# A change to a kernel

A Trainium2 kernel in raw Bass. Each change is traced through the code before it is run; then its result is given, and at the end why.

## The inputs

The reference program's inputs, by name, type and shape:

~~~text
x: float32 [2, 512, 128]
ctx_768: float32 [2, 154, 96]
L0_attn_w_attn: float32 [128, 384]
L0_attn_w_proj: float32 [128, 128]
L0_attn_lambda_q1: float32 [4]
L0_attn_lambda_q2: float32 [4]
L0_attn_lambda_k1: float32 [4]
L0_attn_lambda_k2: float32 [4]
L0_attn_gamma: float32 [8]
L0_xattn_Wq: float32 [128, 1024]
L0_xattn_Wk: float32 [96, 1024]
L0_xattn_Wv: float32 [96, 1024]
L0_xattn_Wo: float32 [1024, 128]
L0_xattn_bo: float32 [128]
L0_ffn_Wr: float32 [128, 8]
L0_ffn_br: float32 [8]
L0_ffn_Wi: float32 [8, 128, 512]
L0_ffn_bi: float32 [8, 512]
L0_ffn_Wg: float32 [8, 128, 512]
L0_ffn_bg: float32 [8, 512]
L0_ffn_Wo: float32 [8, 512, 128]
L0_ffn_bo: float32 [8, 128]
L0_ffn_gamma: float32 [8, 128]
L0_ffn_beta: float32 [8, 128]
~~~

## The kernel

This version passes the check below. Parts that the changes do not touch are left out, as marked.

~~~python
from contextlib import ExitStack
import numpy as np
import concourse.bass as bass
from concourse import mybir
F32 = mybir.dt.float32
F32R = mybir.dt.float32r
BF16 = mybir.dt.bfloat16
I32 = mybir.dt.int32
ALU = mybir.AluOpType
ACT = mybir.ActivationFunctionType
AX = mybir.AxisListType
P = 128
NB, TB, D = 2, 512, 128
T = NB * TB
QT, NT = TB // P, T // P
HD = 4
SH = D // HD
GH = 4
NG = SH // GH
STEPS = NB * NG
# ... lines 21 to 27 left out
XH, XD, KC, DE = 16, 64, 154, 96
XCOLS = XH * KC
XT = -(-XCOLS // P)
XPAD = XT * P
HPC = 3
XCH = -(-XH // HPC)
FOLD_RING = [6, 7, 5, 4]
# ... lines 35 to 44 stand in the diff
V_GROUPS = -(-XT // 3)
NE, F = 8, 512
FT = F // P
MAX_SLOTS = [(3, (0, 1)), (3, (2, 3)), (0, (0, 1, 2, 3)), (2, (0, 1)), (2, (2, 3)), (1, (0, 1, 2, 3))]
ROWS_SLOT = 2
SLOTS = len(MAX_SLOTS)
SLOT_AT = {0: 0, 1: 1, 3: 2, 4: 3, 6: 4, 8: 5}
PAIRS = 8
# ... lines 53 to 55 left out
SCORE_UNITS = []
for _h in (0, 2):
    SCORE_UNITS += [(0, (_h,)), (1, (_h,)), (0, (_h + 1,)), (1, (_h + 1,)), (2, (_h, _h + 1))]
UNITS = len(SCORE_UNITS)
DIAGONAL_DONE = [SCORE_UNITS.index((0, (_h,))) + 1 for _h in range(GH)]
# ... lines 61 to 70 stand in the diff
for _i in range(-2, STEPS - 2):
# ... lines 72 to 77 stand in the diff
for _k in range(XT):
    _banks = [h // HPO for h in segments(_k)]
    OUTPUT_RUNS.append([(_banks.index(c), _banks.count(c), c) for c in sorted(set(_banks))])
OUTPUT_LAST = [max(k for k in range(XT) if c in [h // HPO for h in segments(k)]) for c in range(XOB)]
def decoder_layer(nc, A, out):
    ctx = ExitStack()
    with ctx:
        def sb(name, shape, dt=F32):
            return ctx.enter_context(nc.sbuf_tensor(name, shape, dt))
        def sem(name):
            return ctx.enter_context(nc.semaphore(name))
# ... lines 89 to 97 left out
        ident = cut(columns, 0, P)
# ... lines 99 to 110 left out
        x_tok = sb("x_tok", [P, NT, D])
        scaled_proj = sb("scaled_proj", [P, D])
        lam = sb("lam", [P, 8])
        small = sb("small", [P, 6, NT * XH])
# ... lines 115 to 147 left out
        wqT = sb("wqT", [P, XH // 2, D])
        attn = wqT[:, :, :].rearrange("p a b -> p (a b)").rearrange("p (s i c) -> p s i c", s=STEPS, i=QT)
# ... lines 150 to 152 left out
        turned = [outputs[:, T + TB * b:T + TB * (b + 1)] for b in range(NB)]
        attn_rms = outputs[:, 0:T].rearrange("p (n c) -> p n c", n=NT)
# ... lines 155 to 160 left out
        x1 = sb("x1", [P, NT, D])
# ... lines 162 to 166 left out
        x1T = sb("x1T", [P, 2, T], F32R)
# ... lines 168 to 182 left out
        xneg_rows = sb("xneg_rows", [32, NB, TB], BF16)
        rec = small[:, 5, 0:2 * XH].rearrange("p (n h) -> p n h", n=2)
        duo = [ctx.enter_context(nc.psum_tensor(f"duo{n}", [P, 2, TB], F32)) for n in range(2)]
        bank = [duo[n // 2][:, n % 2, :] for n in range(4)]
        bank += [ctx.enter_context(nc.psum_tensor(f"bank{n}", [P, TB], F32))[:, :] for n in range(4, 8)]
        scratch = nc.dram_tensor("scratch", [NB * D * COMBOS, 2, TB], BF16, kind="Internal").ap()
        S = {n: sem(n) for n in (
# ... lines 190 to 192 left out
            "xproj_taken", "final_ready", "head_inv_done", "head_scaled", "head_done", "qk_ready", "v_ready",
            "v_copied", "high_ready", "parts_ready", "kt_ready", "kt_copied", "fold_ready", "fold_high",
            "fold_low", "max_ready", "slot_free", "neg_high", "neg_low", "rows_ready", "rows_copied",
            "st_ready", "exp_done", "masked", "v_staged", "pv_done", "ot_copied", "otr_done", "head_taken",
            "vb_ready", "vb_copied", "attn_ready", "attnT_ready", "attnT_copied", "proj_ready", "x1_ready",
            "x1T_ready", "x1T_high", "x1T_low", "dve_step", "lam_exp", "lam_in", "xmax_ready", "xmax_taken",
            "xneg_done", "xrows_ready", "xrows_copied", "xst_ready", "xexp_done", "xpv_ready", "xnorm_done",
            "xtr_ready", "xtr_copied", "xproj_ready", "x2_ready", "x2T_ready", "x2T_high", "x2T_low",
# ... lines 201 to 207 stand in the diff
        w_loaded = [sem(f"w_loaded{n}") for n in range(2)]
        block = ctx.enter_context(nc.Block())
        def has(n):
            return 0 <= n < STEPS
        BODIES = range(-2, STEPS + 2)
        def turned_pair(i):
            return (i - 3) // 2 if i >= 3 and i % 2 else None
        def turn_home(i):
# ... lines 216 to 221 stand in the diff
            sp.dma_start(xT[:, 0:TB], A["xT"][:, 0:TB]).then_inc(S["loaded_x"], 16)
            sp.dma_start(xT[:, TB:T], A["xT"][:, TB:T]).then_inc(S["loaded_x1"], 16)
            sp.dma_start(ctx_pad[0:DE, :, P:P + KC], A["ctxT"]).then_inc(S["loaded_cross"], 16)
            sp.dma_start(wk, A["wk"]).then_inc(S["loaded_cross"], 16)
            rows = scratch.rearrange("(b p c) o t -> b o p c t", b=NB, c=COMBOS)
            sp.wait_ge(S["consts_ready"], 2)
            def write(b, o, first, step, n, source, done):
                sp.dma_start(rows[b, o][:, first:first + step * (n - 1) + 1:step, :],
                             source.unsqueeze(1).broadcast_to([P, n, TB])).then_inc(done, 16)
            for b in range(NB):
                for o, source in enumerate((zeros_b, ones_b)):
                    write(b, o, SHIFT_ROW, 1, SHIFT_ROWS, source, S["written0"])
            sp.dma_start(wqT[:, :, :], A["wqT"].rearrange("(a p) d -> p a d", p=P)).then_inc(S["loaded_wq"], 16)
            def write_parts(b):
                sp.wait_ge(S["parts_ready"], 4 * (b + 1))
                for o, table in enumerate((Q_ROWS, K_ROWS)):
# ... lines 238 to 253 left out
            sp.wait_ge(S["written0"], writes + 16 * 2 * NB)
# ... lines 255 to 257 left out
            for i in BODIES:
# ... lines 259 to 264 left out
                if has(i + 3):
                    if i > 0:
                        sp.wait_ge(S["st_ready"], UNITS * i)
# ... lines 268 to 275 left out
            sp.wait_ge(S["st_ready"], UNITS * STEPS)
# ... lines 277 to 290 left out
            sp.wait_ge(S["v_staged"], STEPS)
# ... lines 292 to 294 left out
            sp.wait_ge(S["xpv_ready"], NT * XOB)
# ... lines 296 to 302 left out
        def _(act):
# ... lines 304 to 310 left out
            for b in range(NB):
                act.wait_ge(S["v_ready"], b + 1)
                nc.scalar.copy(v_all[:, b * NG:(b + 1) * NG, :, :].rearrange("p g j d -> p j g d"),
                               bank[4 + b].rearrange("p (j g d) -> p j g d", j=QT, g=NG)).then_inc(S["v_copied"], 1)
            act.dma_start(x_tok[:, :, :], A["x"].rearrange("(n p) d -> p n d", p=P)).then_inc(S["loaded_tok"], 16)
            act.dma_start(wo[:, :, :], A["wo"].rearrange("(k p) d -> p k d", p=P)).then_inc(S["loaded_tok"], 16)
            act.dma_start(gamma_beta[:, :], A["gamma_beta"]).then_inc(S["loaded_tok"], 16)
            for n in range(XH // 2):
# ... lines 319 to 321 left out
                for half in range(2):
                    own = slice(XD * half, XD * (half + 1))
                    nc.scalar.copy(kT[own, 2 * n + half, :], bank[FOLD_RING[n % 4]][own, 0:NB * KC]).then_inc(S["kt_copied"], 1)
            act.wait_ge(S["lam_in"], 1)
            nc.scalar.activation(lam[:, 2:4], lam[:, 0:2], ACT.Exp).then_inc(S["lam_exp"], 1)
            for n in range(NB * XCH):
                b, c = divmod(n, XCH)
                to, w = fold_heads(0, b, c)
                act.wait_ge(S["fold_ready"], n + 1)
                nc.scalar.activation(to, bank[FOLD_RING[n % 4]][:, 0:w * KC].rearrange("p (h s) -> p h s", h=w), ACT.Copy,
                                     scale=0.125).then_inc(S["fold_high"], 1)
            def copy_cross_v(n):
                b, g = divmod(n, V_GROUPS)
# ... lines 335 to 354 stand in the diff
                    act.wait_ge(S["otr_done"], pair - 1)
                nc.scalar.copy(out_t[pair % 2][:, :], bank[6]).then_inc(S["ot_copied"], 1)
            for i in BODIES:
                pair = turned_pair(i)
                if has(i):
                    if i >= 2:
                        act.wait_ge(S["pv_done"], i - 1)
                    if pair is not None:
                        take_out(pair)
                    for u, (part, heads) in enumerate(SCORE_UNITS):
                        act.wait_ge(S["st_ready"], UNITS * i + u + 1)
                        source = bank[EXP_RING[(UNITS * i + u) % 3]]
                        if part < 2:
                            to = pr[i % 2][:, heads[0], TB * part:TB * (part + 1)]
                        else:
                            to = pr[i % 2][:, heads[0]:heads[0] + 2, 2 * TB:HEAD_COLS]
                            source = source.rearrange("p (h t) -> p h t", h=2)
                        nc.scalar.activation(to, source, ACT.Exp).then_inc(S["exp_done"], 1)
                        beside(i, u)
# ... lines 374 to 390 stand in the diff
                    act.wait_ge(S["xpv_ready"], QT * XOB * b)
                for k in range(XT):
                    act.wait_ge(S["xst_ready"], XT * b + k + 1)
                    nc.scalar.activation(xprobs[:, k, :], bank[SCORE_RING[(XT * b + k) % 3]],
                                         ACT.Exp).then_inc(S["xexp_done"], 1)
                    if b == 0 and k == TURN_AT:
                        copy_turned(1)
                    if b == 0 and k == X1T_AT:
                        copy_x1T(1)
                    if b == 1 and k == X2T_AT:
                        copy_x2T(0)
                for t in range(QT):
                    n = QT * b + t
                    for half in range(2):
                        act.wait_ge(S["xtr_ready"], 2 * n + half + 1)
                        nc.scalar.copy(xattnT[:, n % 2, 4 * half:4 * half + 4, :],
# ... lines 407 to 409 left out
            act.wait_ge(S["xpv_ready"], NT * XOB)
# ... lines 411 to 428 left out
            for half in range(2):
                act.wait_ge(S["coefT_ready"], half + 1)
                nc.scalar.copy(coefT[half], bank[6 + half][0:2 * NE, :]).then_inc(S["coefT_copied"], 1)
            to = out.rearrange("(n p) d -> p n d", p=P)
            for half in range(2):
                own = slice(half * QT, (half + 1) * QT)
                act.wait_ge(S["final_ready"], half + 1)
                act.dma_start(to[:, own, :], weighted[:, own, :]).then_inc(S["stored"], 16)
        @block.gpsimd
        def _(pool):
# ... lines 439 to 442 left out
            for n, (region, value) in enumerate(pads):
                nc.gpsimd.memset(region, value).then_inc(S["pads_ready"], 1)
                pool.wait_ge(S["pads_ready"], n + 1)
            for n, (region, value) in enumerate(((ones_b, 1.0), (zeros_b, 0.0))):
# ... lines 447 to 450 left out
            pool.wait_ge(S["v_copied"], NB)
            for i in range(STEPS):
                if i >= 2:
                    pool.wait_ge(S["pv_done"], i - 1)
                at = 16 * (i % 2)
                nc.gpsimd.tensor_copy(v_now[:, i % 2, :, :, at:at + 8],
                                      v_all[:, i, :, :].rearrange("p j (h d) -> p j h d", h=2)).then_inc(S["v_staged"], 1)
                for h in range(GH):
                    pool.wait_ge(S["exp_done"], UNITS * i + DIAGONAL_DONE[h])
# ... lines 460 to 465 stand in the diff
                if e >= 2:
                    pool.wait_ge(S["up_ready"], 4 * FT * (e - 1))
                for m in range(2):
# ... lines 469 to 473 left out
            def residual(e, half):
                n = 2 * e + half
                if half == 0:
                    pool.wait_ge(S[f"rows_loaded{e % 2}"], 16 * (e // 2 + 1))
                    nc.gpsimd.tensor_tensor(rows_e[:, e % 2, 1, :], rows_e[:, e % 2, 1, :], rows_e[:, e % 2, 1, :],
                                            ALU.add).then_inc(S["rows2_ready"], 1)
                    pool.wait_ge(S["rows2_ready"], e + 1)
                if n >= 2:
                    pool.wait_ge(S["down_taken"], n - 1)
                nc.gpsimd.tensor_tensor(xres[:, half, :].rearrange("p (n d) -> p n d", n=QT),
                                        x2d[:, half * QT:(half + 1) * QT, :],
                                        rows_e[:, e % 2, 1:2, :].broadcast_to([P, QT, D]),
                                        ALU.add).then_inc(S["xres_ready"], 1)
            def accumulate(e):
                pool.wait_ge(S["weighted_ready"], e + 1)
                for half in range(2):
# ... lines 490 to 492 left out
                    nc.gpsimd.tensor_tensor(acc[:, own, :], x2[:, own, :] if e == 0 else acc[:, own, :],
                                            weighted[:, own, :], ALU.add).then_inc(S["acc_done"], 1)
            split(0)
            pool.wait_ge(S["xst_ready"], NB * XT)
            pool.wait_ge(S["xpv_ready"], NT * XOB)
# ... lines 498 to 510 left out
        def _(dve):
            count = [0]
            def link(ins):
                count[0] += 1
                ins.then_inc(S["dve_step"], 1)
                dve.wait_ge(S["dve_step"], count[0])
            def rsqrt(y, v, tmp):
                link(nc.vector.tensor_scalar(tmp.bitcast(I32), v.bitcast(I32), 1, None, ALU.logical_shift_right))
                link(nc.vector.tensor_scalar(y.bitcast(I32), tmp.bitcast(I32), -1.0, float(0x5F3759DF),
                                             ALU.mult, ALU.add))
                for _ in range(3):
                    link(nc.vector.tensor_tensor(tmp, y, y, ALU.mult))
                    link(nc.vector.scalar_tensor_tensor(out=tmp, in0=tmp, scalar=-0.5, in1=v, op0=ALU.mult, op1=ALU.mult))
                    link(nc.vector.scalar_tensor_tensor(out=y, in0=tmp, scalar=1.5, in1=y, op0=ALU.add, op1=ALU.mult))
            def statistics(src, tiles, mv, stats):
                for t in range(tiles):
                    ins = nc.vector.bn_stats(stats[:, t, :], src[:, t, :])
                    if t == tiles - 1:
                        link(ins)
                for t in range(tiles):
                    ins = nc.vector.bn_aggr(mv[:, t, :], stats[:, t, :])
                    if t == tiles - 1:
                        link(ins)
            def layer_norm(dst, src, tiles):
                stats = small[:, 0, 0:6 * tiles].rearrange("p (n c) -> p n c", c=6)
                mv = small[:, 1, 0:2 * tiles].rearrange("p (n c) -> p n c", c=2)
                v, y, tmp = small[:, 2, 0:tiles], small[:, 3, 0:tiles], small[:, 4, 0:tiles]
                statistics(src, tiles, mv, stats)
                link(nc.vector.tensor_scalar(v, mv[:, :, 1], LN_EPS, None, ALU.add))
                rsqrt(y, v, tmp)
                for t in range(tiles):
                    ins = nc.vector.tensor_scalar(dst[:, t, :], src[:, t, :], mv[:, t, 0:1], y[:, t:t + 1],
                                                  ALU.subtract, ALU.mult)
                return ins
            nc.vector.memset(kT, 0.0).then_inc(S["zeroed"], 1)
            for b in range(NB):
                for o in range(2):
                    own = slice(b * TB, (b + 1) * TB)
                    n = 2 * b + o
                    dve.wait_ge(S["high_ready"], n + 1)
                    link(nc.vector.scalar_tensor_tensor(out=rest[:, o, :], in0=bank[n], scalar=[0.25, 1.0][o],
                                                        in1=parts[:, o, 0, own], op0=ALU.mult, op1=ALU.subtract))
# ... lines 553 to 557 left out
            nc.vector.tensor_scalar(bgh[:, :, :], bg, 0.5, None, ALU.mult).then_inc(S["bgh_ready"], 1)
            lv = lambdas
            link(nc.vector.tensor_tensor(small[:, 0, 0:8].rearrange("p (a d) -> p a d", a=2), lv[:, :, 0, :],
                                         lv[:, :, 1, :], ALU.mult))
            nc.vector.tensor_reduce(lam[:, 0:2], small[:, 0, 0:8].rearrange("p (a d) -> p a d", a=2), AX.X,
                                    ALU.add).then_inc(S["lam_in"], 1)
            link(nc.vector.tensor_scalar(scaled_proj[:, :], w_proj, gamma_col, 1.0 - LAMBDA_INIT,
                                         ALU.mult, ALU.mult))
# ... lines 566 to 579 left out
            def head_math(pair, home):
# ... lines 581 to 585 left out
                nc.vector.tensor_scalar(odd, odd, lam[:, 5:6], None, ALU.mult).then_inc(S["head_scaled"], 1)
                dve.wait_ge(S["head_scaled"], pair + 1)
                nc.vector.tensor_tensor(head_val[:, :, :], o[:, :, 0:8],
                                        head_inv[:, :].unsqueeze(2).broadcast_to([P, 2 * QT * GH, 8]),
                                        ALU.mult).then_inc(S["head_taken"], 1)
                val = head_val[:, :, :].rearrange("p (m two e) d -> p two e m d", two=2, e=2)
                dve.wait_ge(S["head_taken"], pair + 1)
                nc.vector.tensor_tensor(attn[:, 2 * pair:2 * pair + 2, :, :].rearrange("p s i (h d) -> p s (i h) d", h=2),
                                        val[:, 0], val[:, 1], ALU.add).then_inc(S["head_done"], 1)
# ... lines 595 to 599 left out
            def take_slot(i, n):
# ... lines 601 to 606 left out
                dve.wait_ge(S["max_ready"], SLOTS * s + n + 1)
# ... lines 608 to 613 left out
                nc.vector.tensor_reduce(neg_max[:, s % 2, heads[0]:heads[-1] + 1, qt], source, AX.X, ALU.max,
                                        negate=True).then_inc(S["slot_free"], 1)
            def body(i):
                pair = turned_pair(i)
                for u in range(UNITS):
                    if has(i + 2) and u in SLOT_AT:
                        take_slot(i, SLOT_AT[u])
                        if i == -2:
# ... lines 622 to 635 stand in the diff
                    s = i + 2
                    m = neg_max[:, s % 2, :, :]
                    dve.wait_ge(S["slot_free"], SLOTS * (s + 1))
                    nc.vector.tensor_copy(neg_maxb[:, s % 2, 0, :, :], m).then_inc(S["neg_high"], 1)
# ... lines 640 to 673 stand in the diff
                n, c = divmod(m, XCH)
                t = n % QT
                w = min(HPC, XH - HPC * c)
                ring = MAX_RING[n // QT]
                if m == QT * XCH:
                    dve.wait_ge(S["xrows_ready"], 1)
                dve.wait_ge(S["xmax_ready"], m + 1)
                nc.vector.tensor_reduce(xneg[:, t, HPC * c:HPC * c + w],
                                        bank[ring[m % QT_CHUNKS % len(ring)]][:, 0:w * KC].rearrange("p (h s) -> p h s", s=KC),
                                        AX.X, ALU.max, negate=True).then_inc(S["xmax_taken"], 1)
                if c == XCH - 1:
                    dve.wait_ge(S["xmax_taken"], m + 1)
                    link(nc.vector.tensor_copy(xnegb[:, t, 0, :], xneg[:, t, :]))
                    nc.vector.tensor_tensor(xnegb[:, t, 1, :], xneg[:, t, :], xnegb[:, t, 0, :],
# ... lines 688 to 696 stand in the diff
                ins = nc.vector.tensor_tensor(x1[:, t, :], x1[:, t, :], bo_bc, ALU.add)
            link(ins)
            low_part(1)
            for b in range(NB):
                for t in range(QT):
# ... lines 702 to 704 left out
                    for k in range(XT):
                        if k in OUTPUT_LAST:
                            c = OUTPUT_LAST.index(k)
                            w = min(HPO, XH - HPO * c)
                            own = slice(HPO * c, HPO * c + w)
# ... lines 710 to 712 left out
                            nc.vector.tensor_tensor(xattn[:, n % 2, :].rearrange("p (h d) -> p h d", h=XH)[:, own, :],
                                                    o[:, :, 0:64],
                                                    rec[:, n % 2, own].unsqueeze(2).broadcast_to([P, w, 64]),
                                                    ALU.mult).then_inc(S["xnorm_done"], 1)
# ... lines 717 to 720 left out
                nc.vector.tensor_tensor(x2[:, own, :], bank[b].rearrange("p (n d) -> p n d", n=QT),
                                        x1[:, own, :], ALU.add).then_inc(S["xproj_taken"], 1)
                dve.wait_ge(S["xproj_taken"], b + 1)
                layer_norm(x2[:, own, :], x2[:, own, :], QT).then_inc(S["x2_ready"], 1)
# ... lines 725 to 755 left out
            stats = small[:, 0, 0:6 * NT].rearrange("p (n c) -> p n c", c=6)
            mv = small[:, 1, 0:2 * NT].rearrange("p (n c) -> p n c", c=2)
            v, y, tmp = small[:, 2, 0:NT], small[:, 3, 0:NT], small[:, 4, 0:NT]
            def gated(e, half, f):
# ... lines 760 to 763 left out
                nc.vector.scalar_tensor_tensor(out=hidden[half][:, f, :], in0=gate[:, f, :], scalar=1.0,
                                               in1=gelu[:, f, :], op0=ALU.add, op1=ALU.mult).then_inc(S["hidden_done"], 1)
            def take(e, half):
# ... lines 767 to 771 left out
                nc.vector.tensor_tensor(r[:, own, :], bank[4 + half].rearrange("p (n d) -> p n d", n=QT),
                                        xres[:, half, :].rearrange("p (n d) -> p n d", n=QT),
                                        ALU.add).then_inc(S["down_taken"], 1)
# ... lines 775 to 779 left out
            def apply(e, own, done):
                link(nc.vector.tensor_tensor(row[:, 0, own], y[:, own], coef[:, own, NE + e], ALU.mult))
                nc.vector.scalar_tensor_tensor(out=coef[:, own, e], in0=mv[:, own, 0], scalar=-1.0, in1=row[:, 0, own],
                                               op0=ALU.mult, op1=ALU.mult).then_inc(S["coef_ready"], 1)
# ... lines 784 to 795 left out
            dve.wait_ge(S["xtr_ready"], 2 * NT)
            nc.vector.tensor_scalar(x2d, x2, 2.0, None, ALU.mult).then_inc(S["applied"], 1)
# ... lines 798 to 825 left out
            for half, own in enumerate(halves):
# ... lines 827 to 829 left out
                layer_norm(weighted[:, own, :], weighted[:, own, :], QT).then_inc(S["final_ready"], 1)
        @block.tensor
        def _(pe):
# ... lines 833 to 846 left out
            for n in range(XH // 2):
                if n >= 4:
                    pe.wait_ge(S["kt_copied"], 2 * (n - 3))
                elif n == 2:
                    pe.wait_ge(S["v_copied"], NB)
# ... lines 852 to 855 left out
            def fold_chunk(n):
# ... lines 857 to 859 left out
                for m, h in enumerate(range(XH)[FOLD_HEADS[c]]):
                    ins = nc.tensor.matmul(bank[FOLD_RING[n % 4]][:, m * KC:(m + 1) * KC],
                                           wqT[:, h // 2, :], kT[:, h, b * KC:(b + 1) * KC],
                                           start=True, stop=True)
                ins.then_inc(S["fold_ready"], 1)
            for n in range(NB * XCH - len(FOLD_AT)):
# ... lines 866 to 868 left out
            pe.wait_ge(S["parts_ready"], 8)
            pe.wait_ge(S["v_copied"], NB)
            pe.wait_ge(S["pads_ready"], 10)
# ... lines 872 to 878 stand in the diff
                qt, heads = MAX_SLOTS[n]
                home, w = duo[g % 2], (qt + 1) * P
                if n == 0:
                    pe.wait_ge(stack_loaded[b], 16 * (s // 4 + 1))
                    pe.wait_ge(alone_loaded[b], 16 * GH * (s // 4 + 1))
                two_before_taken(g)
                each = TB // w if qt < 2 else 1
                for m, h in enumerate(heads):
                    to, at = home[:, m // each, :], w * (m % each)
                    nc.tensor.matmul(to[:, at:at + w], stacks[:, b, 0, qt * P:(qt + 1) * P], k_alone[b][:, h, 0:w],
                                     start=(at == 0), stop=False, skip_group_check=True)
                for m in range(len(heads) // each):
                    to = home[:, m, 0:each * w].rearrange("p (h t) -> p h t", h=each)[:, :, qt * P:w]
                    ins = nc.tensor.matmul(to, identb[:, :], maskb[:, :].unsqueeze(1).broadcast_to([P, each, P]),
# ... lines 893 to 901 left out
            def score_unit(i, u):
# ... lines 903 to 905 left out
                if u == 0 and i == 0:
                    pe.wait_ge(S["fold_low"], NB * XCH)
                n = UNITS * i + u
                part, heads = SCORE_UNITS[u]
                if n >= 3:
                    pe.wait_ge(S["exp_done"], n - 2)
                to = bank[EXP_RING[n % 3]]
                for m, h in enumerate(heads):
                    for j, t, k, col in EXP_PARTS[part]:
                        at = col + m * TB // 2
# ... lines 916 to 919 left out
            def values(s, blocks):
                pe.wait_ge(S["masked"], GH * (s + 1))
                pe.wait_ge(S["exp_done"], UNITS * (s + 1))
                pe.wait_ge(S["v_staged"], s + 1)
                if s % 2 == 0 and s:
                    pe.wait_ge(S["ot_copied"], s // 2)
                for n in blocks:
                    j, t, k, col = VALUE_BLOCKS[n]
                    for h in range(GH):
                        ins = nc.tensor.matmul(bank[6][32 * h:32 * h + 32, t * P:(t + k) * P], v_now[:, s % 2, j, h // 2, :],
                                               pr[s % 2][:, h, col:col + k * P], start=(n == 0 and s % 2 == 0),
                                               stop=(n == len(VALUE_BLOCKS) - 1), skip_group_check=True)
                if n == len(VALUE_BLOCKS) - 1:
                    ins.then_inc(S["pv_done"], 1)
            def turn_pair(i, pair):
# ... lines 935 to 937 left out
                elif i < STEPS:
                    pe.wait_ge(S["rows_copied"], STEPS)
# ... lines 940 to 943 left out
            def body(i):
                pair = turned_pair(i)
                for u in range(UNITS):
                    if has(i + 2) and u in SLOT_AT:
                        max_slot(i, SLOT_AT[u])
                        if i == -2:
                            fold_chunk(FOLD_AT[SLOT_AT[u]])
                    if i == STEPS - 2 and SLOT_AT.get(u) == ROWS_SLOT:
                        pe.wait_ge(S["slot_free"], SLOTS * STEPS)
                        turn_rows(STEPS - 1, bank[3])
                    if has(i):
                        score_unit(i, u)
                    if pair is not None and u == TURN_TICK:
                        turn_pair(i, pair)
                    if has(i - 1) and u in VALUE_TICKS:
                        values(i - 1, VALUE_TICKS[u])
                    beside(i, u)
            def cross_value_group(n):
                b, g = divmod(n, V_GROUPS)
# ... lines 963 to 971 stand in the diff
                        at = max(P + k * P - KC * h, 0)
                        h = min(h, XH - 1)
                        ins = nc.tensor.matmul(to[:, 130 * m + 65 * s:130 * m + 65 * s + 65],
                                               ctx_pad[:, b, at:at + P],
                                               wv[:, h, :], start=True, stop=True)
                ins.then_inc(S["vb_ready"], 1)
            def turn_outputs(b):
# ... lines 979 to 997 stand in the diff
                w = min(HPC, XH - HPC * c) * KC
                ring = MAX_RING[n // QT]
                if m % QT_CHUNKS >= len(ring):
# ... lines 1001 to 1040 stand in the diff
                    pe.wait_ge(S["xrows_copied"], n // QT + 1)
                for half in range(2):
                    pe.wait_ge(S["xnorm_done"], XOB * (n + 1))
# ... lines 1044 to 1047 left out
                    for k in range(4):
                        ins = nc.tensor.transpose(bank[6 + half][:, k * P:(k + 1) * P],
                                                  xattn[:, n % 2, (4 * half + k) * P:(4 * half + k + 1) * P], ident)
                    ins.then_inc(S["xtr_ready"], 1)
            def cross_projection(n):
                pe.wait_ge(S["xtr_copied"], 2 * n + 2)
                to = bank[n // QT]
                for k in range(XH // 2):
                    ins = nc.tensor.matmul(to[:, (n % QT) * D:(n % QT + 1) * D], xattnT[:, n % 2, k, :], wo[:, k, :],
# ... lines 1057 to 1063 left out
            for b in range(NB):
                for k in range(XT):
                    m = XT * b + k
                    if k == 0:
                        pe.wait_ge(S["xrows_copied"], b + 1)
                        pe.wait_ge(S["x1T_low"], b + 1)
                        if b:
                            pe.wait_ge(S["xnorm_done"], QT * XOB * b)
                        else:
                            pe.wait_ge(S["exp_done"], UNITS * STEPS)
                    if m >= 3:
                        pe.wait_ge(S["xexp_done"], m - 2)
                    to = bank[SCORE_RING[m % 3]]
# ... lines 1077 to 1091 left out
                if b == 0:
                    pe.wait_ge(S["vb_copied"], NB * V_GROUPS)
                    pe.wait_ge(S["x1T_low"], NB)
                pe.wait_ge(S["xexp_done"], XT * (b + 1))
                for t in range(QT):
                    n = QT * b + t
                    started, done = [], OUTPUT_LAST
                    for k in range(XT):
                        for first, heads, c in OUTPUT_RUNS[k]:
                            if c not in started and n:
                                pe.wait_ge(S["xnorm_done"], XOB * (n - 1) + c + 1)
                            at = 65 * (segments(k)[first] % HPO)
# ... lines 1104 to 1120 left out
            def up(e, half):
# ... lines 1122 to 1124 left out
                for f in range(FT):
                    cols = slice(f * P, (f + 1) * P)
                    n = (2 * e + half) * FT + f
                    for m in range(2):
                        to = bank[2 * (f % 2) + m]
# ... lines 1130 to 1151 left out
            pe.wait_ge(S["xnorm_done"], NT * XOB)
            pe.wait_ge(S["x2T_low"], 1)
            for e in range(NE):
# ... lines 1155 to 1157 left out
                else:
                    turn_x2(1)
                    pe.wait_ge(S["x2T_copied"], NB)
                    pe.wait_ge(S["xnorm_done"], NT * XOB)
# ... lines 1162 to 1165 left out
                    pe.wait_ge(S["x2T_low"], NB)
# ... lines 1167 to 1218 left out
~~~

## The check

Each version is built for the chip and then run in the instruction-level simulator with its race detector on. The run must end, and the outputs must be finite and agree with the reference within bounds. A version can fail by a data race, a semaphore race, a deadlock, NaN or inf, wrong values, a read of memory that it has not written, or a refusal by the build. The simulator fills memory that was never written with NaN and refuses most reads of bytes that still belong to an earlier tile.

## Change 1, to the kernel above

~~~diff
--- before.py
+++ after.py
@@ -35,10 +35,11 @@
 FOLD_HEADS = [slice(HPC * c, min(HPC * (c + 1), XH)) for c in range(XCH)]
 HPO = 7
 XOB = -(-XH // HPO)
-MAX_RING, SCORE_RING = [[3, 4, 2], [1, 2]], [2, 3, 4]
-NORM_BANK = [2, 5]
+MAX_RING, SCORE_RING = [[1, 2], [1, 2]], [2, 3, 4]
+NORM_BANK = 5
+ROWS_BANK = [5, 7]
 VALUE_MAX = [3, 6, 9, 12, 15, 18]
-TURN_AT, PROJ_AT, X1T_AT = 4, 6, 15
+TURN_AT, PROJ_AT, X1T_AT = 9, 12, 19
 X2T_AT = 14
 XTR_AT, XPROJ_AT = 6, 13
 QT_CHUNKS = QT * XCH
@@ -61,10 +62,12 @@
 EXP_RING = [4, 5, 7]
 HEAD_COLS = 10 * P
 FOLD_AT = {n: NB * XCH - SLOTS + n for n in range(SLOTS)}
-V_AT = [{2: 0, 5: 1, 8: 2}, {5: 3, 7: 4, 9: 5}]
-MAX_TICK = 4
-MAX_EARLY = UNITS - MAX_TICK
-V_BESIDE_MAX = {MAX_EARLY + 1 + 2 * n: 6 + n for n in range(NB * V_GROUPS - 6)}
+ROOTS_BODY, NORM_TICK = 10, 9
+NORM_BODIES = {11: 0, 12: 1, 13: 2}
+V_AT = {STEPS - 2: {3: 0, 5: 1, 7: 2, 9: 3}, STEPS - 1: {1: 4, 3: 5, 6: 6, 8: 7},
+        STEPS: {0: 8, 3: 9, 5: 10, 8: 11}, STEPS + 1: {1: 12, 2: 13}}
+CHUNK_TICKS = [(STEPS - 2, u) for u in range(3, UNITS)] + [(STEPS - 1, u) for u in range(UNITS)] + [(STEPS, u) for u in range(7)]
+CHUNK_AT = {at: m for m, at in enumerate(CHUNK_TICKS)}
 VALUE_BLOCKS = sorted((j, t, k, TB * part + col) for part, blocks in enumerate(EXP_PARTS) for j, t, k, col in blocks)
 TURN_SLOT = sum(1 for t in SLOT_AT if t < TURN_TICK)
 RING = []
@@ -72,6 +75,8 @@
     RING += [("max", SLOTS * (_i + 2) + n) for n in range(SLOTS)]
     if _i >= 3 and _i % 2:
         RING.insert(len(RING) - SLOTS + TURN_SLOT, ("turn", (_i - 3) // 2))
+    if _i in NORM_BODIES:
+        RING.append(("norm", NORM_BODIES[_i]))
 def segments(k):
     return [h for h in range(XH) if h * KC < (k + 1) * P and (h + 1) * KC > k * P]
 OUTPUT_RUNS = []
@@ -201,7 +206,7 @@
             "x2T_copied", "split_done", "up_ready", "gelu_done", "tanh_done", "hidden_done", "down_ready",
             "down_taken", "logits_ready", "gate_exp_in", "gate_exp", "xres_ready", "weighted_ready", "acc_done",
             "applied", "coef_ready", "coefT_ready", "coefT_copied", "corr_ready", "stored", "bgh_ready",
-            "rows2_ready")}
+            "rows2_ready", "squared", "roots_ready", "proj_added")}
         alone_loaded = [sem(f"alone_loaded{n}") for n in range(4)]
         stack_loaded = [sem(f"stack_loaded{n}") for n in range(4)]
         shift_loaded = [sem(f"shift_loaded{n}") for n in range(4)]
@@ -216,6 +221,16 @@
             if i < STEPS - 2:
                 return duo[RING.index(("turn", turned_pair(i))) % 2][:, 0, :]
             return bank[3] if i < STEPS else bank[7]
+        def attn_flat(b):
+            return wqT[:, :, :].rearrange("p a b -> p (a b)")[:, b * TB:(b + 1) * TB]
+        def scale_heads(engine, b, t):
+            roots = small[:, 3, 0:NG * QT * 2].rearrange("p (s i h) -> p s i h", s=NG, i=QT)
+            return engine.tensor_tensor(
+                attn_rms[:, b * QT + t, :].rearrange("p (g h d) -> p g h d", g=NG, h=2),
+                attn[:, b * NG:(b + 1) * NG, t, :].rearrange("p g (h d) -> p g h d", h=2),
+                roots[:, :, t, :].unsqueeze(3).broadcast_to([P, NG, 2, 8]), ALU.mult)
+        def norm_home(n, b):
+            return bank[NORM_BANK] if b else duo[RING.index(("norm", n)) % 2][:, 0, :]
         @block.sync
         def _(sp):
             sp.dma_start(w_attn, A["w_attn"]).then_inc(S["loaded_x"], 16)
@@ -335,20 +350,20 @@
                 w = min(3, XT - 3 * g)
                 act.wait_ge(S["vb_ready"], n + 1)
                 nc.scalar.copy(vblock[:, b, 3 * g:3 * g + w, :],
-                               bank[n % 2][:, 0:130 * w].rearrange("p (k c) -> p k c", k=w)).then_inc(S["vb_copied"], 1)
+                               bank[0][:, 0:130 * w].rearrange("p (k c) -> p k c", k=w)).then_inc(S["vb_copied"], 1)
             def copy_turned(b):
                 act.wait_ge(S["attnT_ready"], b + 1)
-                nc.scalar.copy(turned[b], bank[NORM_BANK[b]]).then_inc(S["attnT_copied"], 1)
+                nc.scalar.copy(turned[b], norm_home(0, b)).then_inc(S["attnT_copied"], 1)
             def copy_x1T(b):
                 act.wait_ge(S["x1T_ready"], b + 1)
-                nc.scalar.copy(x1T[:, 0, b * TB:(b + 1) * TB], bank[NORM_BANK[b]]).then_inc(S["x1T_high"], 1)
+                nc.scalar.copy(x1T[:, 0, b * TB:(b + 1) * TB], norm_home(2, b)).then_inc(S["x1T_high"], 1)
             def beside(i, u):
-                if i >= STEPS - 2:
-                    n = V_AT[i - STEPS + 2].get(u)
-                    if n is not None:
-                        copy_cross_v(n)
-                    if (i, u) == (STEPS - 1, 1):
-                        copy_turned(0)
+                if (i, u) == (12, 0):
+                    copy_turned(0)
+                if (i, u) == (14, 0):
+                    copy_x1T(0)
+                if i in V_AT and u in V_AT[i]:
+                    copy_cross_v(V_AT[i][u])
             def take_out(pair):
                 act.wait_ge(S["pv_done"], 2 * pair + 2)
                 if pair >= 2:
@@ -374,17 +389,15 @@
                 else:
                     if pair is not None:
                         take_out(pair)
-                    if i == STEPS:
-                        copy_x1T(0)
+                    for u in range(UNITS):
+                        beside(i, u)
             def copy_max_rows(b):
                 act.wait_ge(S["xrows_ready"], b + 1)
-                nc.scalar.copy(xneg_rows[:, b, :], bank[7][0:32, 0:TB // 2].bitcast(BF16)).then_inc(S["xrows_copied"], 1)
+                nc.scalar.copy(xneg_rows[:, b, :], bank[ROWS_BANK[b]][0:32, 0:TB // 2].bitcast(BF16)).then_inc(S["xrows_copied"], 1)
             def copy_x2T(b):
                 act.wait_ge(S["x2T_ready"], b + 1)
                 nc.scalar.copy(x2T[:, b * TB:(b + 1) * TB], bank[6 + b]).then_inc(S["x2T_copied"], 1)
                 nc.scalar.copy(x2Tr[:, 0, b * TB:(b + 1) * TB], bank[6 + b]).then_inc(S["x2T_high"], 1)
-            for n in V_BESIDE_MAX.values():
-                copy_cross_v(n)
             for b in range(NB):
                 copy_max_rows(b)
                 if b:
@@ -460,6 +473,14 @@
                     blocks = pr[i % 2][:, h, 0:TB].rearrange("p (j t) -> p j t", j=QT)
                     nc.gpsimd.affine_select(out=blocks, in_=blocks, compare_op=ALU.is_ge, fill=0.0, base=0,
                                             pattern=[[0, QT], [1, P]], channel_multiplier=-1).then_inc(S["masked"], 1)
+                if i == ROOTS_BODY - 1:
+                    pool.wait_ge(S["head_done"], NG // 2)
+                    nc.gpsimd.tensor_tensor(turned[0], attn_flat(0), attn_flat(0), ALU.mult).then_inc(S["squared"], 1)
+                if i == ROOTS_BODY:
+                    pool.wait_ge(S["roots_ready"], 1)
+                    for t in range(QT):
+                        ins = scale_heads(nc.gpsimd, 0, t)
+                    ins.then_inc(S["attn_ready"], 1)
             def split(e):
                 n = e % 2
                 pool.wait_ge(w_loaded[n], 16 * (e // 2 + 1))
@@ -622,14 +643,14 @@
                             fold_low(FOLD_AT[SLOT_AT[u]])
                     if i == STEPS - 2 and SLOT_AT.get(u) == ROWS_SLOT:
                         copy_rows(STEPS - 1, bank[3])
-                    if (i, u) == (STEPS - 2, 3):
-                        head_rms(0)
-                    if (i, u) == (STEPS - 1, 3):
+                    if (i, u) == (ROOTS_BODY, 5):
+                        head_roots(0)
+                    if (i, u) == (13, 2):
                         first_norm(0)
-                    if (i, u) == (STEPS, 2):
+                    if (i, u) == (14, 1):
                         low_part(0)
-                    if i == STEPS and u >= MAX_TICK:
-                        take_maximum(u - MAX_TICK)
+                    if (i, u) in CHUNK_AT:
+                        take_maximum(CHUNK_AT[i, u])
                     if pair is not None and u == TURN_TICK:
                         head_math(pair, turn_home(i))
                 if has(i + 2):
@@ -640,34 +661,35 @@
                     dve.wait_ge(S["neg_high"], s + 1)
                     nc.vector.tensor_tensor(neg_maxb[:, s % 2, 1, :, :], m, neg_maxb[:, s % 2, 0, :, :],
                                             ALU.subtract).then_inc(S["neg_low"], 1)
-            def head_rms(b):
-                dve.wait_ge(S["head_done"], NG // 2 * (b + 1))
+            def head_roots(b):
                 heads = NG * QT * 2
-                own = slice(b * NG, (b + 1) * NG)
                 ms, v, y, tmp = (small[:, n, 0:heads] for n in (1, 2, 3, 4))
-                flat = wqT[:, :, :].rearrange("p a b -> p (a b)")[:, b * TB:(b + 1) * TB]
-                link(nc.vector.tensor_tensor(turned[b], flat, flat, ALU.mult))
+                if b:
+                    dve.wait_ge(S["head_done"], NG // 2 * (b + 1))
+                    link(nc.vector.tensor_tensor(turned[b], attn_flat(b), attn_flat(b), ALU.mult))
+                else:
+                    dve.wait_ge(S["squared"], 1)
                 link(nc.vector.tensor_reduce(ms, turned[b].rearrange("p (n d) -> p n d", d=8), AX.X, ALU.add))
                 link(nc.vector.tensor_scalar(v, ms, 0.125, RMS_EPS, ALU.mult, ALU.add))
                 rsqrt(y, v, tmp)
-                roots = y.rearrange("p (s i h) -> p s i h", s=NG, i=QT)
-                for t in range(QT):
-                    ins = nc.vector.tensor_tensor(
-                        attn_rms[:, b * QT + t, :].rearrange("p (g h d) -> p g h d", g=NG, h=2),
-                        attn[:, own, t, :].rearrange("p g (h d) -> p g h d", h=2),
-                        roots[:, :, t, :].unsqueeze(3).broadcast_to([P, NG, 2, 8]), ALU.mult)
-                ins.then_inc(S["attn_ready"], 1)
+                if b:
+                    for t in range(QT):
+                        ins = scale_heads(nc.vector, b, t)
+                    ins.then_inc(S["attn_ready"], 1)
+                else:
+                    nc.vector.tensor_copy(lam[:, 6:7], lam[:, 5:6]).then_inc(S["roots_ready"], 1)
             def first_norm(b):
                 own = slice(b * QT, (b + 1) * QT)
                 if b == 0:
                     dve.wait_ge(S["loaded_tok"], 48)
                 dve.wait_ge(S["proj_ready"], b + 1)
-                link(nc.vector.tensor_tensor(x1[:, own, :], bank[NORM_BANK[b]].rearrange("p (n d) -> p n d", n=QT),
-                                             x_tok[:, own, :], ALU.add))
+                nc.vector.tensor_tensor(x1[:, own, :], norm_home(1, b).rearrange("p (n d) -> p n d", n=QT),
+                                        x_tok[:, own, :], ALU.add).then_inc(S["proj_added"], 1)
+                dve.wait_ge(S["proj_added"], b + 1)
                 layer_norm(x1[:, own, :], x1[:, own, :], QT).then_inc(S["x1_ready"], 1)
             def low_part(b):
                 dve.wait_ge(S["x1T_high"], b + 1)
-                nc.vector.tensor_tensor(x1T[:, 1, b * TB:(b + 1) * TB], bank[NORM_BANK[b]],
+                nc.vector.tensor_tensor(x1T[:, 1, b * TB:(b + 1) * TB], norm_home(2, b),
                                         x1T[:, 0, b * TB:(b + 1) * TB].bitcast(F32),
                                         ALU.subtract).then_inc(S["x1T_low"], 1)
             def take_maximum(m):
@@ -688,9 +710,7 @@
                                             ALU.subtract).then_inc(S["xneg_done"], 1)
             for i in BODIES:
                 body(i)
-            for m in range(MAX_EARLY, QT_CHUNKS):
-                take_maximum(m)
-            head_rms(1)
+            head_roots(1)
             first_norm(1)
             dve.wait_ge(S["x1T_ready"], NB)
             for t in range(NT):
@@ -872,7 +892,10 @@
             def two_before_taken(g):
                 if g >= 2:
                     kind, n = RING[g - 2]
-                    pe.wait_ge(S["slot_free"] if kind == "max" else S["head_taken"], n + 1)
+                    if kind == "norm":
+                        pe.wait_ge([S["attnT_copied"], S["proj_added"], S["x1T_low"]][n], 1)
+                    else:
+                        pe.wait_ge(S["slot_free"] if kind == "max" else S["head_taken"], n + 1)
             def max_slot(i, n):
                 s = i + 2
                 g, b = RING.index(("max", SLOTS * s + n)), s % 4
@@ -963,9 +986,10 @@
                 if n == 0:
                     pe.wait_ge(S["loaded_wv"], 16)
                     pe.wait_ge(S["slot_free"], SLOTS * STEPS)
-                if n >= 2:
-                    pe.wait_ge(S["vb_copied"], n - 1)
-                to = bank[n % 2]
+                    pe.wait_ge(S["x1T_low"], 1)
+                else:
+                    pe.wait_ge(S["vb_copied"], n)
+                to = bank[0]
                 for m, k in enumerate(range(3 * g, min(3 * g + 3, XT))):
                     for s in range(2):
                         h = segments(k)[0] + s
@@ -979,19 +1003,25 @@
                 pe.wait_ge(S["attn_ready"], b + 1)
                 if b:
                     pe.wait_ge(S["exp_done"], UNITS * STEPS)
+                else:
+                    two_before_taken(RING.index(("norm", 0)))
                 for t in range(QT):
-                    ins = nc.tensor.transpose(bank[NORM_BANK[b]][:, t * P:(t + 1) * P], attn_rms[:, b * QT + t, :], ident)
+                    ins = nc.tensor.transpose(norm_home(0, b)[:, t * P:(t + 1) * P], attn_rms[:, b * QT + t, :], ident)
                 ins.then_inc(S["attnT_ready"], 1)
             def project(b):
                 pe.wait_ge(S["attnT_copied"], b + 1)
+                if b == 0:
+                    two_before_taken(RING.index(("norm", 1)))
                 for t in range(QT):
-                    ins = nc.tensor.matmul(bank[NORM_BANK[b]][:, t * D:(t + 1) * D], turned[b][:, t * P:(t + 1) * P],
+                    ins = nc.tensor.matmul(norm_home(1, b)[:, t * D:(t + 1) * D], turned[b][:, t * P:(t + 1) * P],
                                            scaled_proj[:, :], start=True, stop=True)
                 ins.then_inc(S["proj_ready"], 1)
             def turn_x1(b):
                 pe.wait_ge(S["x1_ready"], b + 1)
+                if b == 0:
+                    two_before_taken(RING.index(("norm", 2)))
                 for t in range(QT):
-                    ins = nc.tensor.transpose(bank[NORM_BANK[b]][:, t * P:(t + 1) * P], x1[:, b * QT + t, :], ident)
+                    ins = nc.tensor.transpose(norm_home(2, b)[:, t * P:(t + 1) * P], x1[:, b * QT + t, :], ident)
                 ins.then_inc(S["x1T_ready"], 1)
             def max_chunk(m):
                 n, c = divmod(m, XCH)
@@ -1001,40 +1031,35 @@
                     pe.wait_ge(S["xmax_taken"], m - len(ring) + 1)
                 elif m == QT_CHUNKS:
                     pe.wait_ge(S["xmax_taken"], m)
-                elif m == 0:
-                    pe.wait_ge(S["exp_done"], UNITS * STEPS)
+                else:
+                    pe.wait_ge(S["slot_free"], SLOTS * STEPS)
                     pe.wait_ge(S["x1T_low"], 1)
                 nc.tensor.matmul(bank[ring[m % QT_CHUNKS % len(ring)]][:, 0:w], x1T[:, 0, n * P:(n + 1) * P],
                                  fold[:, 0, n // QT, HPC * KC * c:HPC * KC * c + w],
                                  start=True, stop=True).then_inc(S["xmax_ready"], 1)
-            def beside(i, u):
-                if i == STEPS - 1 and u == 1:
-                    turn_outputs(0)
-                if i == STEPS - 1 and u == 3:
-                    project(0)
-                if i in (STEPS - 2, STEPS - 1) and u in V_AT[i - STEPS + 2]:
-                    cross_value_group(V_AT[i - STEPS + 2][u])
-                if i == STEPS and u == 1:
-                    turn_x1(0)
-                if i == STEPS and u >= MAX_TICK:
-                    max_chunk(u - MAX_TICK)
-            for i in BODIES:
-                body(i)
             def max_rows_of(b):
                 pe.wait_ge(S["xneg_done"], QT * (b + 1))
                 if b == 0:
-                    pe.wait_ge(S["head_taken"], PAIRS)
+                    pe.wait_ge(S["exp_done"], UNITS * STEPS)
                 else:
                     pe.wait_ge(S["xtr_copied"], 2 * QT)
                 for t in range(QT):
-                    ins = nc.tensor.transpose(bank[7][0:32, t * P // 2:(t + 1) * P // 2].bitcast(BF16),
+                    ins = nc.tensor.transpose(bank[ROWS_BANK[b]][0:32, t * P // 2:(t + 1) * P // 2].bitcast(BF16),
                                               xnegb[:, t, :, :].rearrange("p a h -> p (a h)"), identb[:, :])
                 ins.then_inc(S["xrows_ready"], 1)
-            for m in range(MAX_EARLY, QT_CHUNKS):
-                max_chunk(m)
-                if m in V_BESIDE_MAX:
-                    cross_value_group(V_BESIDE_MAX[m])
-            max_rows_of(0)
+            def beside(i, u):
+                if i in NORM_BODIES and u == NORM_TICK:
+                    (turn_outputs, project, turn_x1)[NORM_BODIES[i]](0)
+                if i in V_AT and u in V_AT[i]:
+                    cross_value_group(V_AT[i][u])
+                if (i, u) in CHUNK_AT:
+                    max_chunk(CHUNK_AT[i, u])
+                if (i, u) == (STEPS + 1, 0):
+                    max_rows_of(0)
+            for i in BODIES:
+                body(i)
+            for i in BODIES:
+                body(i)
             pe.wait_ge(S["ind_loaded"], 16)
             def cross_transposes(n):
                 if n % QT == 0:
~~~

### Trace

1. The diff, hunk by hunk.
 - Constants: `MAX_RING` becomes banks 1 and 2 for both halves, `NORM_BANK` becomes 5, `ROWS_BANK = [5, 7]`, and the later ticks `TURN_AT`, `PROJ_AT`, `X1T_AT` move.
 - Tables: `ROOTS_BODY`, `NORM_BODIES`, a new `V_AT`, and `CHUNK_AT` over (body, tick).
 - `RING`: one ("norm", n) entry at the end of bodies 11, 12, 13.
 - Semaphores `squared`, `roots_ready`, `proj_added` are new.
 - Helpers `attn_flat`, `scale_heads`, `norm_home`.
 - ACT: cross V is read from bank 0 only; `copy_turned(0)` at (12,0), `copy_x1T(0)` at (14,0); row copies read `ROWS_BANK`.
 - Pool: squares `attn_flat(0)` after step 9, scales heads after step 10.
 - DVE: `head_roots` replaces `head_rms`, `first_norm(0)` at (13,2), `low_part(0)` at (14,1), chunks by `CHUNK_AT`.
 - PE: `two_before_taken` learns "norm", V groups use bank 0, norm stages take ring homes, `max_rows_of(0)` moves to (17,0), and the body loop is re-placed after `beside`.

2. Sizes. `STEPS` = 2·8 = 16, `UNITS` = 10, `SLOTS` = 6, `XCH` = 6, `QT_CHUNKS` = 24. `CHUNK_TICKS` has 7 (body 14, ticks 3..9) + 10 + 7 = 24 entries, so every m from 0 to 23 is placed. `XT` = ceil(2464/128) = 20 and `V_GROUPS` = 7, so 14 V groups; `V_AT` names 0..13. Both tables are complete.

3. Pool and DVE chain for half 0. Pool at i = 9 waits `head_done` ≥ 4; pair 3 is made in body 9, which needs values of step 7 and nothing from Pool after its step 8. `squared` then feeds `dve.wait_ge(S["squared"], 1)` at (10,5). DVE writes `small[:, 3]` and, after the linked `rsqrt`, increments `roots_ready`; Pool reads the roots and increments `attn_ready`. Can DVE overwrite `small[:, 3]` too early? Its next printed writer is `first_norm(0)`, which waits `proj_ready`, behind `attnT_ready`, behind `attn_ready`. Closed. All Pool operands are SBUF, so the Trainium skill's ban on GpSimd in PSUM is respected.

4. Is there a cycle in the norm stages? PE (11,9) waits `attn_ready`, from Pool after step 10. ACT (12,0) copies; PE (12,9) projects; DVE (13,2) adds and normalises; PE (13,9) turns x1; ACT (14,0) copies; DVE (14,1) makes the low part; PE (14,3) waits `x1T_low` ≥ 1. Every arrow points forward. The ring reuse is guarded by `attnT_copied`, `proj_added`, `x1T_low`. No cycle here.

5. Banks 0, 1, 2 from body 14. Maximum slots stop at body 13 because `has(i + 2)` fails at 14. `cross_value_group(0)` and `max_chunk(0)` wait `slot_free` ≥ 96 and `x1T_low` ≥ 1. Group n then waits `vb_copied` ≥ n, chunk m waits `xmax_taken` ≥ m−1. Within one sweep of the bodies this is ordered. Bank 5 for rows: `max_rows_of(0)` at (17,0) waits `exp_done` ≥ 160, so bank 5 has been drained of scores.

6. The loop placement. After the new `beside`, the added lines are:
 `for i in BODIES:` / `body(i)` / `for i in BODIES:` / `body(i)`.
 Is one of the two a context line of some other loop? The removed side has one PE loop, before `max_rows_of`; the added side has two adjacent ones in the same function. The hunk header gives 35 new lines, and counting from the `xmax_taken` wait through `if n % QT == 0:` gives 35 with both copies. So PE issues all twenty bodies, −2 to 17, twice. DVE and ACT keep a single loop.

7. Does the second sweep block? Its waits are `wait_ge` on counts that only grow: `stack_loaded[0]` ≥ 16, `alone_loaded[0]` ≥ 64, `slot_free`, `exp_done` ≥ n−2, `masked`, `pv_done`-related ones. All printed ones were reached in the first sweep. PE therefore does not stop at those; it starts writing PSUM at once. A hang at this place is not shown.

8. First accesses of the second sweep. Body −2, u = 0 calls `max_slot(-2, 0)`: s = 0, g = 0, home `duo[0]`, slot (3, (0, 1)), w = 512, `each` = 1. `two_before_taken(0)` waits for nothing since g < 2. The matmuls write `home[:, 0, :]` and `home[:, 1, :]`, banks 0 and 1.

9. Who still uses bank 0? In the first sweep `cross_value_group(13)` at (17,2) writes bank 0 after `vb_copied` ≥ 13, then increments `vb_ready` to 14. ACT waits that and does `nc.scalar.copy(vblock..., bank[0]...)`, raising `vb_copied` to 14. Does PE wait on 14 before slot 0? The rest of body 17 can only turn pair 7; ACT runs `take_out(pair)` before its `beside` ticks of body 17, so `ot_copied` = 8 precedes that copy and says nothing of it. `values` is off because `has(16)` is false. The printed waits at slot 0 are DMA counts already met. PE write and ACT read of bank 0 are unordered.

10. Bank 5 likewise. `max_rows_of(0)` increments `xrows_ready`; ACT's `copy_max_rows(0)` reads bank 5 only after all its bodies. The second sweep's body −2 calls `fold_chunk(FOLD_AT[0])`, n = 12 − 6 = 6, `FOLD_RING[2]` = bank 5. Part of `fold_chunk`'s waits are left out, but it would take a wait on `xrows_copied`, or on a count that follows that copy, to order this, and such counts belong to another phase. This is supporting only. Banks 1 and 2 for the last chunks are covered at that moment, since `xneg_done` ≥ 4 at (17,0) follows all 24 reductions.

11. Later consequences. The second `turn_outputs(0)`, `project(0)` and `turn_x1(0)` raise `attnT_ready`, `proj_ready` and `x1T_ready` to 2, and `xmax_ready` reaches 48, so ACT and DVE pass their half-1 waits before half-1 data exists. Those would give more races and wrong values. All these increments come from PE alone, so they are wrong counts, not increments competing from two engines.

12. Weighing. The re-timed schedule is consistent in one sweep; the duplicated PE loop breaks it. The earliest fault met is the second sweep's slot 0 matmul on bank 0 against ACT's copy of cross V group 13, with no ordering in any schedule. The Trainium skill's PSUM page adds that a TensorE write and a ScalarE read in one bank and quadrant are a collision. Wrong values lie behind it. The forecast is a data race.

Verdict before the run: it fails with a data race (chance of passing: 2 in 100).

### Result

The version deadlocked.

~~~text
DeadlockException: Deadlock detected!
simulate(): machine quiescent with 47 timeline(s) still parked — deadlock:
  core 0 I-1361: parked on SemWait { wait: SyncWait { sync_type: semaphore, id: 141, ant_name: Some("exp_done"), wait_mode: sem_ge_imm, wait_value: Some(133), wait_reg: None }, receive_overhead_ns: 35 }
  core 0 I-1960: parked on SemWait { wait: SyncWait { sync_type: semaphore, id: 134, ant_name: Some("max_ready"), wait_mode: sem_ge_imm, wait_value: Some(92), wait_reg: None }, receive_overhead_ns: 7 }
  core 0 I-220: parked on SemWait { wait: SyncWait { sync_type: semaphore, id: 139, ant_name: Some("rows_copied"), wait_mode: sem_ge_imm, wait_value: Some(15), wait_reg: None }, receive_overhead_ns: 0 }
[cut]
~~~

## Trying a fix

The list is cut, and its visible part shows no `proj_added` wait. `max_ready` 92 is DVE's `take_slot` at (13,1): 6·15+1+1. `exp_done` 133 is Pool's second mask of step 13: 130+3. In `RING`, ("norm", 1) precedes max 90 and 91, so PE's slot 91 at (13,1) waits `proj_added` ≥ 1. Its only source, `first_norm(0)`, stands at DVE (13,2), behind `take_slot`: a cycle that step 4 missed. PE never issues score unit (13,1). The `rows_copied` wait likely trails. The added `(i, u) == (13, 2)` set it off. The repair here adds the projection after PE (12,9) and before DVE's slot 91; tick 0 of body 13 keeps the ring. The other norm releases point forward. The duplicated PE loop of step 6 is real and goes too.

~~~diff
--- before.py
+++ after.py
@@ -646,5 +646,5 @@
                     if (i, u) == (ROOTS_BODY, 5):
                         head_roots(0)
-                    if (i, u) == (13, 2):
+                    if (i, u) == (13, 0):
                         first_norm(0)
                     if (i, u) == (14, 1):
@@ -1059,6 +1059,4 @@
             for i in BODIES:
                 body(i)
-            for i in BODIES:
-                body(i)
             pe.wait_ge(S["ind_loaded"], 16)
             def cross_transposes(n):
~~~

At (13,0) DVE takes slot 90, which needs only slot 89, then meets `proj_ready` from PE (12,9). `proj_added` then frees PE's slot 91, so the cycle is gone. With one PE sweep, the counts return to their totals and bank 0 is not rewritten under ACT's copy. The remaining risk is a fault in bodies 14 to 17 or the cross phase, which the run never reached and where some waits are left out. Chance of passing: 85 in 100.

The patched version passed the check.

The pass bears out the cure: the cycle is gone, and `max_rows_of(0)` and the cross phase run to the end. The patched version was not run on a chip. Removing the doubled loop was not tested alone. "Its only source" is loose: `first_norm(1)` also raises `proj_added`, after the bodies. "Needs only slot 89" is false: slot 90 also waits `stack_loaded[b]` and `alone_loaded[b]`. The claim that slot 91 is the one that waits on `proj_added` leans on the left-out `TURN_TICK`, though the parked wait for 92 fits it. DVE gives up taking slot 91 before the projection; by the printed code DVE tick (12, 9) would serve too.

## Why change 1 failed

The deciding rule is that waits which engines meet in program order must not form a cycle. Before the change, `RING` held only "max" and "turn" entries, and the first norm used a fixed bank in bodies 15 and 16, after the last slot in body 13. No slot waited on it. A chip would hang too; the Trainium skill's hang page lists unsatisfiable waits as a cause.

The trace in hindsight. Step 4 went wrong. Its "No cycle here" is false. The arrows that it lists do point forward, but "Every arrow points forward" leaves out the one from the ring's guard: it names `proj_added` as a guard without finding which slot waits on it. Writing out the ring around body 13 and comparing tick 1 with `if (i, u) == (13, 2):` would have shown the backward arrow. `SLOT_AT` and the order in the DVE `body` are both printed.

Step 12's "consistent in one sweep" is therefore false. So is step 7's "All printed ones were reached in the first sweep", because the first sweep stops in body 13. Step 6's doubled `for i in BODIES:` loop is really there, and the patched version removes it. However, PE never left body 13 of the first sweep, so the race of steps 8 and 9 was not run. Ranking it as "the earliest fault met" was wrong.

To carry over. When an entry is added to a shared buffer ring, write out which later slot waits on its release, and check that the releasing engine reaches the release before any wait of its own that needs, directly or through another engine, that slot or work issued after it. Do this for the first pass before ranking a fault that only a later pass can meet.
